# A change to a kernel

A Trainium2 kernel in Tile for eight cores. Each change is traced through the code before it is run; then its result is given, and at the end why.

## The inputs

From the reference program:

~~~python
kernel_name = 'mk_vit_tower_postln_d1_tok_img256_r4_fcc871'
~~~

The reference program's inputs, by name, type and shape, before any split over the cores:

~~~text
x: bfloat16 [8, 64, 128, 64]
L0_tok_W: bfloat16 [64, 1152]
L0_attn_Q: bfloat16 [8, 64, 64]
L0_attn_E: bfloat16 [8, 64, 64]
L0_ffn_Wr: bfloat16 [64, 8]
L0_ffn_br: bfloat16 [8]
L0_ffn_W1: bfloat16 [8, 64, 64]
L0_ffn_b1: bfloat16 [8, 64]
L0_ffn_g1: bfloat16 [8, 64]
L0_ffn_be1: bfloat16 [8, 64]
L0_ffn_m1: bfloat16 [8, 64]
L0_ffn_v1: bfloat16 [8, 64]
L0_ffn_W2: bfloat16 [8, 64, 64]
L0_ffn_b2: bfloat16 [8, 64]
L0_ffn_g2: bfloat16 [8, 64]
L0_ffn_be2: bfloat16 [8, 64]
L0_ffn_m2: bfloat16 [8, 64]
L0_ffn_v2: bfloat16 [8, 64]
L0_ffn_Wo: bfloat16 [8, 64, 64]
L0_ffn_bo: bfloat16 [8, 64]
~~~

## The kernel

This version passes the check below. Lines that stand in the diff are not repeated here, as marked.

~~~python
import ml_dtypes
import numpy as np
from concourse import bass, mybir
BF = mybir.dt.bfloat16
F32 = mybir.dt.float32
AF = mybir.ActivationFunctionType
OP = mybir.AluOpType
AX = mybir.AxisListType
LN_EPS = 1e-5
BN_EPS = 1e-3
def input_shard_spec():
# ... lines 12 to 345 stand in the diff
                OP.mult,
            )
            ev2 = T([128, 8, 256], name=f"ev2_{hf}")
            with tc.collective(replica_groups=G, shared_outs=[ev2[:]], sems=1, stream=f"out{hf}") as cc:
                (recv,) = cc.sems
                cc.remote_dma_broadcast_einops(ev2[:], o[:], remote_sem=recv, repeat="R p f -> S p R f")
                cc.wait_inc(recv, 16, acquire=[ev2[:]])
            for b in range(4):
                eng = nc.sync if b % 2 == 0 else nc.scalar
                eng.dma_start(out=ov[hf, b], in_=ev2[b * 32 : b * 32 + 32, :, :])
~~~

## The check

Each version is built for the chip and then run in the instruction-level simulator with its race detector on. The run must end, and the outputs must be finite and agree with the reference within bounds. A version can fail by a data race, a semaphore race, a deadlock, NaN or inf, wrong values, a read of memory that it has not written, or a refusal by the build. The simulator fills memory that was never written with NaN and refuses most reads of bytes that still belong to an earlier tile. Tile gives a tile its slot at its first write; tiles of one tag take their slots in the order in which the code first writes them, while other ready work may be reordered; a deadlock over slots is found when the kernel is built. The race detector takes semaphore waits and drains, with what follows from them, as order. Queue order serves between TensorE's matmuls and transposes, except in the row-tile case below; on another engine it does not order a compute instruction's write after an earlier compute instruction's read, whatever the distance. It also counts as data races, when nothing orders them, two engines on one PSUM bank and 32-partition quadrant, reads included; two matmuls from different row tiles of one tiling mode into one bank and quadrant; and two Pool instructions in which different Q7 cores both read or both write the same 16 partitions, the cores being counted from each operand's start partition. A wait on an engine's compute instruction covers its earlier compute instructions. Most reads of SBUF or PSUM bytes last written under another tensor's name are refused, padding included.

## Change 1, to the kernel above

~~~diff
--- before.py
+++ after.py
@@ -12,334 +12,409 @@
     return {"x": (None, None, None, ("core_a", "core_b", "hbm"))}
 def _consts():
     eye = np.eye(128)
+    e64 = np.eye(64)
     half = np.arange(128) // 64
     same = (half[:, None] == half[None, :]).astype(np.float64)
-    cen = eye - same / 64
-    ones = same / 64
+    cen64 = e64 - 1.0 / 64
+    f = np.concatenate([np.arange(9), np.arange(9)])
+    p = np.arange(16)
+    ang = 2 * np.pi * f[:, None] * p[None, :] / 16
+    dft = np.where(np.arange(18)[:, None] < 9, np.cos(ang), -np.sin(ang)) / 4
+    d4 = np.zeros((128, 64))
+    for ob in range(4):
+        for a in range(2):
+            for q in range(8):
+                d4[ob * 18 : ob * 18 + 18, ob * 16 + q * 2 + a] = dft[:, a * 8 + q]
+    ii = np.concatenate([e64, e64], axis=0)
+    c1 = np.concatenate([d4, ii, ii, eye], axis=1)
     u = np.arange(128) % 64
     mask = (u[:, None] <= np.arange(64)[None, :]).astype(np.float64)
     em = np.zeros((128, 4, 8))
     for g in range(4):
         em[:64, g, 2 * g] = 1
         em[64:, g, 2 * g + 1] = 1
-    big = np.concatenate([eye, cen, ones, mask, em.reshape(128, 32)], axis=1)
+    c2 = np.concatenate([mask, np.concatenate([cen64, cen64], 0) / 2, same * (np.eye(128) * 0 + 1) / 64, np.concatenate([cen64, cen64], 0), em.reshape(128, 32)], axis=1)
     sel8 = np.zeros((8, 4, 128))
-    sel4 = np.zeros((8, 4, 128))
     for g in range(4):
         sel8[2 * g, g, :64] = 1
         sel8[2 * g + 1, g, 64:] = 1
-        sel4[g, g, :] = 1
-    small = np.concatenate([sel8.reshape(8, 512), sel4.reshape(8, 512), np.full((8, 128), 8.0)], axis=1)
-    f = np.arange(9)[:, None]
-    p = np.arange(16)[None, :]
-    ang = 2 * np.pi * f * p / 16
-    dft = np.concatenate([np.cos(ang), -np.sin(ang)], axis=0) / 4
+    c3 = np.concatenate([sel8.reshape(8, 512), np.full((8, 128), 8.0)], axis=1)
     lt = np.zeros((8, 128, 8))
     for pid in range(8):
         lt[pid, :, :pid] = 1
     b = lambda a: np.ascontiguousarray(a.astype(ml_dtypes.bfloat16))
-    return b(big), b(small), b(dft), np.ascontiguousarray(lt.astype(np.float32))
+    return b(c1), b(c2), b(c3), b(lt)
 def kernel(tc, ins, outs):
     nc = tc.nc
     out = outs[0]
     G = [list(range(8))]
-    big_np, small_np, dft_np, lt_np = _consts()
-    big_d = nc.inline_tensor(big_np, name="c_big")
-    small_d = nc.inline_tensor(small_np, name="c_small")
-    dft_d = nc.inline_tensor(dft_np, name="c_dft")
+    c1_np, c2_np, c3_np, lt_np = _consts()
+    c1_d = nc.inline_tensor(c1_np, name="c_one")
+    c2_d = nc.inline_tensor(c2_np, name="c_two")
+    c3_d = nc.inline_tensor(c3_np, name="c_three")
     lt_d = nc.inline_tensor(lt_np, name="c_lt")
-    pid = nc.sync.partition_id()
-    with tc.sbuf_pool(name="sb", bufs=1) as sb, tc.psum_pool(name="ps", bufs=8) as pp:
+    with (
+        tc.sbuf_pool(name="sb", bufs=1) as sb,
+        tc.psum_pool(name="ps", bufs=8) as pp,
+        tc.manual_schedule(engines={mybir.EngineType.PE}),
+    ):
         cnt = [0]
         def T(shape, dt=BF, name=None):
             return sb.tile(shape, dt, name=name)
         def P(shape=(128, 512), dt=F32):
             cnt[0] += 1
             return pp.tile(list(shape), dt, name=f"ps{cnt[0]}", tag="ps")
-        mm = nc.tensor.matmul
-        w18 = T([18, 64, 2, 64], name="w18")
-        w_in = ins["L0_tok_W"].rearrange("o (k c) -> k o c", k=18)
-        nc.sync.dma_start(out=w18[:, :, 0, :], in_=w_in)
-        nc.scalar.dma_start(out=w18[:, :, 1, :], in_=w_in)
-        dft = T([18, 16], name="dft")
-        nc.scalar.dma_start(out=dft[:], in_=dft_d[:, :])
+        def mm(o, lhsT, rhs, start=True, stop=True, skip=False):
+            return nc.tensor.matmul(o, lhsT=lhsT, rhs=rhs, start=start, stop=stop, skip_group_check=skip)
+        def flat(ap):
+            n = len(ap.shape) - 1
+            names = " ".join("abcdef"[:n])
+            return ap.rearrange(f"p {names} -> p ({names})")
+        v, s, gps = nc.vector, nc.scalar, nc.gpsimd
+        H = [slice(0, 64), slice(64, 128)]
+        w16 = T([72, 16, 2, 64], name="w16")
+        W = ins["L0_tok_W"].rearrange("(oo ob) (k c) -> (ob k) oo c", ob=4, k=18)
+        nc.sync.dma_start(out=w16[:, 0:8, 0, :], in_=W[:, 0:8])
+        nc.scalar.dma_start(out=w16[:, 8:16, 0, :], in_=W[:, 8:16])
+        c1 = T([128, 320], name="c1")
+        nc.sync.dma_start(out=c1[:], in_=c1_d[:, :])
+        d4, ii, dup, ident = c1[0:72, 0:64], c1[:, 64:128], c1[:, 64:192], c1[:, 192:320]
         xs = T([128, 4, 136, 8], name="xs")
-        xr = ins["x"].rearrange("(b h) c t v -> (h c) b (t v)", h=2) if False else None
         xin = ins["x"].rearrange("(b h) c t v -> b (h c) (t v)", h=2)
         for b4 in range(4):
-            eng = nc.sync if b4 % 2 == 0 else nc.scalar
-            eng.dma_start(out=xs[:, b4, 0:128, :].rearrange("p t v -> p (t v)"), in_=xin[b4])
-        big = T([128, 480], name="big")
-        nc.sync.dma_start(out=big[:], in_=big_d[:, :])
-        ident, cen, ones = big[:, 0:128], big[:, 128:256], big[:, 256:384]
-        mask = big[:, 384:448]
-        emask = big[:, 448:480].rearrange("p (g e) -> p g e", g=4)
-        lt = T([128, 8], F32, name="lt")
+            eng = nc.scalar if b4 % 2 == 0 else nc.sync
+            eng.dma_start(out=flat(xs[:, b4, 0:128, :]), in_=xin[b4])
+        qd = T([128, 8, 64], name="qd")
+        q_in = ins["L0_attn_Q"].rearrange("h i j -> i h j")
+        nc.sync.dma_start(out=qd[H[0]], in_=q_in)
+        nc.sync.dma_start(out=qd[H[1]], in_=q_in)
+        e_n = T([64, 8, 2, 64], name="e_n")
+        nc.sync.dma_start(out=e_n[:, :, 0, :], in_=ins["L0_attn_E"].rearrange("h i j -> i h j"))
+        c2 = T([128, 352], name="c2")
+        nc.sync.dma_start(out=c2[:], in_=c2_d[:, :])
+        mask, cen_h, ones, cen2 = c2[:, 0:64], c2[:, 64:128], c2[:, 128:256], c2[:, 256:320]
+        emask = c2[:, 320:352].rearrange("p (g e) -> p g e", g=4)
+        lt = T([128, 8], name="lt")
+        pid = nc.sync.partition_id()
         nc.sync.dma_start(out=lt[:], in_=lt_d[bass.ds(pid, 1), :, :].rearrange("o p r -> (o p) r"))
-        qb = T([128, 8, 128], name="qb")
-        e_n = T([64, 8, 2, 64], name="e_n")
-        eb = T([128, 8, 128], name="eb")
+        w1s = T([128, 8, 64], name="w1s")
+        w1_in = ins["L0_ffn_W1"].rearrange("e d h -> d e h")
+        nc.sync.dma_start(out=w1s[H[0]], in_=w1_in)
+        nc.sync.dma_start(out=w1s[H[1]], in_=w1_in)
         w2b = T([128, 4, 128], name="w2b")
-        wb = T([128, 16, 128], name="wb")
-        for t in (wb, qb, eb, w2b):
-            nc.gpsimd.memset(t[:], 0.0)
-        q_in = ins["L0_attn_Q"].rearrange("h i j -> i h j")
-        nc.sync.dma_start(out=qb[0:64, :, 0:64], in_=q_in)
-        nc.scalar.dma_start(out=qb[64:128, :, 64:128], in_=q_in)
-        e_in = ins["L0_attn_E"].rearrange("h i j -> i h j")
-        nc.sync.dma_start(out=e_n[:, :, 0, :], in_=e_in)
-        nc.scalar.dma_start(out=e_n[:, :, 1, :], in_=e_in)
+        w2_in = ins["L0_ffn_W2"].rearrange("(g e) h k -> e h g k", e=2)
+        wo = T([128, 4, 64], name="wo")
         names = ["b1", "g1", "be1", "m1", "v1", "b2", "g2", "be2", "m2", "v2"]
         vec = T([40, 128], name="vec")
         for i, n in enumerate(names):
-            nc.gpsimd.dma_start(out=vec[4 * i : 4 * i + 4, :], in_=ins["L0_ffn_" + n].rearrange("(g e) h -> g (e h)", g=4))
-        w1s = T([128, 8, 64], name="w1s")
-        w1_in = ins["L0_ffn_W1"].rearrange("e d h -> d e h")
-        nc.sync.dma_start(out=w1s[0:64], in_=w1_in)
-        nc.scalar.dma_start(out=w1s[64:128], in_=w1_in)
-        w2_in = ins["L0_ffn_W2"].rearrange("(g e) h k -> e h g k", e=2)
-        nc.sync.dma_start(out=w2b[0:64, :, 0:64], in_=w2_in[0])
-        nc.scalar.dma_start(out=w2b[64:128, :, 64:128], in_=w2_in[1])
-        wo = T([128, 4, 64], name="wo")
-        nc.sync.dma_start(out=wo[:], in_=ins["L0_ffn_Wo"].rearrange("(g e) k d -> (e k) g d", e=2))
+            gps.dma_start(out=vec[4 * i : 4 * i + 4, :], in_=ins["L0_ffn_" + n].rearrange("(g e) h -> g (e h)", g=4))
         wr = T([128, 8], name="wr")
-        nc.gpsimd.dma_start(out=wr[0:64, :], in_=ins["L0_ffn_Wr"][:, :])
-        nc.gpsimd.dma_start(out=wr[64:128, :], in_=ins["L0_ffn_Wr"][:, :])
+        gps.dma_start(out=wr[H[0], :], in_=ins["L0_ffn_Wr"][:, :])
+        gps.dma_start(out=wr[H[1], :], in_=ins["L0_ffn_Wr"][:, :])
         br = T([1, 8], name="br")
-        nc.gpsimd.dma_start(out=br[:], in_=ins["L0_ffn_br"].rearrange("(o e) -> o e", o=1))
+        gps.dma_start(out=br[:], in_=ins["L0_ffn_br"].rearrange("(o e) -> o e", o=1))
         bo = T([8, 64], name="bo")
-        nc.gpsimd.dma_start(out=bo[:], in_=ins["L0_ffn_bo"][:, :])
-        small = T([8, 1152], name="small")
-        nc.gpsimd.dma_start(out=small[:], in_=small_d[:, :])
-        sel8 = small[:, 0:512].rearrange("p (g m) -> p g m", g=4)
-        eights = small[0:1, 1024:1152]
+        gps.dma_start(out=bo[:], in_=ins["L0_ffn_bo"][:, :])
+        c3 = T([8, 640], name="c3")
+        gps.dma_start(out=c3[:], in_=c3_d[:, :])
+        sel8 = c3[:, 0:512].rearrange("p (g m) -> p g m", g=4)
+        eights = c3[0:1, 512:640]
+        s.preload_act_table_set("natural_log_exp_and_others")
+        warm = T([128, 512], name="warm")
+        v.memset(warm[:], 0.0)
         eps_ln = T([128, 1], F32, name="eps_ln")
         eps_bn = T([128, 1], F32, name="eps_bn")
-        nc.vector.memset(eps_ln[:], LN_EPS)
-        nc.vector.memset(eps_bn[:], BN_EPS)
-        stb = T([128, 8, 128], name="stb")
-        gb0 = T([128, 4, 128], name="gb0")
-        nc.vector.memset(stb[:], 0.0)
-        nc.vector.memset(gb0[:], 0.0)
+        v.memset(eps_ln[:], LN_EPS)
+        v.memset(eps_bn[:], BN_EPS)
+        g0b = T([128, 4, 2, 128], name="g0b")
+        v.memset(g0b[:], 0.0)
+        mblk = T([128, 4, 128], name="mblk")
+        v.memset(mblk[:], 0.0)
+        v.memset(w2b[:], 0.0)
+        nc.sync.dma_start(out=w2b[H[0], :, 0:64], in_=w2_in[0])
+        nc.sync.dma_start(out=w2b[H[1], :, 64:128], in_=w2_in[1])
+        nc.sync.dma_start(out=wo[:], in_=ins["L0_ffn_Wo"].rearrange("(g e) k d -> (e k) g d", e=2))
+        wps = P()
+        for i in range(5):
+            mm(wps[:], warm[:, 0:128], warm[:])
+        wt2 = T([128, 16, 16, 4], name="wt2")
         for ib in range(2):
-            wp = P()
-            for o in range(32):
-                src = w18[:, ib * 32 + o].rearrange("k d c -> k (d c)")
-                mm(wp[:, o * 16 : o * 16 + 16], lhsT=src, rhs=dft[:], start=True, stop=True)
-            wv = wp[:].rearrange("c (o p) -> c p o", o=32)
-            nc.vector.tensor_copy(wb[0:64, :, ib * 32 : ib * 32 + 32], wv[0:64])
-            nc.scalar.copy(wb[64:128, :, 64 + ib * 32 : 64 + ib * 32 + 32], wv[64:128])
-        ht = T([128, 4, 128], name="ht")
+            v.tensor_copy(w16[:, ib * 8 : ib * 8 + 8, 1, :], w16[:, ib * 8 : ib * 8 + 8, 0, :])
+            wp = P((128, 8, 64))
+            for o in range(8):
+                mm(wp[:, o, :], flat(w16[:, ib * 8 + o]), d4)
+            dst = wt2[:, :, ib * 8 : ib * 8 + 8, :]
+            src = wp[:].rearrange("c oo (ob qa) -> c qa oo ob", ob=4)
+            if ib == 0:
+                v.tensor_copy(dst, src)
+            else:
+                s.copy(dst, src)
+        for i in range(3):
+            mm(wps[:], warm[:, 0:128], warm[:])
+        zs = T([128, 2, 4, 128], name="zs")
+        sn = T([128, 4, 2, 64], name="sn")
         for b4 in range(4):
-            nc.gpsimd.tensor_copy(xs[:, b4, 128:136, :], xs[:, b4, 127:128, :].to_broadcast([128, 8, 8]))
-            tk = P((128, 128))
-            for p in range(16):
-                rhs = xs[:, b4, p : p + 121 : 8, :]
-                mm(tk[:], lhsT=wb[:, p, :], rhs=rhs, start=p == 0, stop=p == 15)
-            tv = tk[:].rearrange("p (n v) -> p v n", n=16)
-            nc.scalar.copy(ht[:, b4, :].rearrange("p (v n) -> p v n", n=16), tv)
-            ts = tk[:].rearrange("p (n s v) -> p s v n", n=16, s=2)
-            for s in range(2):
-                x = b4 * 2 + s
-                nc.vector.tensor_copy(stb[0:64, x, 0:64].rearrange("p (v n) -> p v n", n=16), ts[0:64, s])
-                nc.vector.tensor_copy(stb[64:128, x, 64:128].rearrange("p (v n) -> p v n", n=16), ts[64:128, s])
-        snb = T([128, 8, 128], name="snb")
-        for i in range(2):
-            sp = P()
-            for k in range(4):
-                mm(sp[:, k * 128 : k * 128 + 128], lhsT=stb[:, i * 4 + k, :], rhs=ident, start=True, stop=True)
-            nc.scalar.copy(snb[:, i * 4 : i * 4 + 4, :].rearrange("p x j -> p (x j)"), sp[:])
+            v.tensor_copy(xs[:, b4, 128:136, :], xs[:, b4, 127:128, :].to_broadcast([128, 8, 8]))
+            zt = [P((128, 17, 8)) for _ in range(2)]
+            for q in range(8):
+                for hf in range(2):
+                    mm(zt[hf][:], wt2[H[hf], 2 * q : 2 * q + 2].rearrange("c a oo ob -> c (a oo ob)"), xs[H[hf], b4, q : q + 129 : 8, :], start=q == 0, stop=q == 7)
+            for hf in range(2):
+                for a in range(2):
+                    dst = zs[H[a], hf, b4, :].rearrange("p (v n) -> p v n", n=16)
+                    src = zt[hf][H[a], a : a + 16, :].rearrange("p n v -> p v n")
+                    (v.tensor_copy if hf == 0 else s.copy)(dst, src)
+            if b4 % 2 == 1:
+                sp = P((128, 2, 2, 64))
+                for bb in range(2):
+                    for hf in range(2):
+                        mm(sp[:, bb, hf, :], zs[:, hf, b4 - 1 + bb, :], ii)
+                (v.tensor_copy if b4 == 1 else s.copy)(flat(sn[:, b4 - 1 : b4 + 1]), flat(sp[:]))
+        st2 = T([128, 2, 512], name="st2")
+        for hf in range(2):
+            dp = P()
+            mm(dp[:], dup, flat(zs[:, hf]))
+            (v.tensor_copy if hf == 0 else s.copy)(st2[:, hf, :], dp[:])
+        gp = P((128, 4, 64))
+        for b4 in range(4):
+            for hf in range(2):
+                mm(gp[H[hf], b4, :], sn[:, b4, hf, :], sn[:, b4, hf, :])
         gc = T([128, 4, 64], name="gc")
-        g0b = T([128, 4, 128], name="g0b")
-        gp0 = P()
-        gp = P()
-        for b4 in range(4):
-            x = 2 * b4
-            mm(gp0[:, b4 * 128 : b4 * 128 + 128], lhsT=snb[:, x, :], rhs=snb[:, x, :], start=True, stop=True)
-        for b4 in range(4):
-            for s in range(2):
-                x = 2 * b4 + s
-                mm(gp[:, b4 * 128 : b4 * 128 + 128], lhsT=snb[:, x, :], rhs=snb[:, x, :], start=b4 == 0 and s == 0, stop=s == 1, skip_group_check=True)
-        gpv = gp[:].rearrange("p (b j) -> p b j", b=4)
-        nc.vector.tensor_copy(gc[0:64], gpv[0:64, :, 0:64])
-        nc.scalar.copy(gc[64:128], gpv[64:128, :, 64:128])
-        nc.vector.tensor_copy(g0b[:].rearrange("p b j -> p (b j)"), gp0[:])
+        v.tensor_copy(flat(gc[:]), flat(gp[:]))
+        v.tensor_copy(e_n[:, :, 1, :], e_n[:, :, 0, :])
+        ep = P()
+        for h in range(8):
+            mm(ep[:, h * 64 : h * 64 + 64], flat(e_n[:, h]), cen2[0:64, :])
+        evv = ep[:].rearrange("p (hp h2 i) -> p h2 hp i", h2=2, hp=4)
+        et = T([128, 2, 4, 64], name="et")
+        s.copy(et[:], evv)
+        epair = T([128, 4, 64], name="epair")
+        for h2 in range(2):
+            gps.tensor_copy(epair[H[h2]], et[H[h2], h2])
+        qtp = P((128, 4, 64))
+        for hp in range(4):
+            mm(qtp[:, hp, :], flat(qd[0:64, 2 * hp : 2 * hp + 2, :]), ident[0:64, 0:64])
+        qt = T([128, 4, 64], name="qt")
+        s.copy(flat(qt[:]), flat(qtp[:]))
+        qs = T([128, 4, 2, 512], name="qs")
+        def queries(hp):
+            for hf in range(2):
+                qp = P()
+                mm(qp[:], flat(qd[H[hf], 2 * hp : 2 * hp + 2, :]), st2[H[hf], hf, :])
+                s.copy(qs[:, hp, hf, :], qp[:])
+        queries(0)
+        queries(1)
+        ysb = T([128, 4, 2, 4, 64], name="ysb")
+        for bp in range(2):
+            yb = [P((128, 2, 4, 64)) for _ in range(2)]
+            for bb in range(2):
+                for hf in range(2):
+                    for h2 in range(2):
+                        mm(yb[hf][H[h2], bb], gc[H[hf], bp * 2 + bb, :], flat(et[H[hf], h2]))
+            for hf in range(2):
+                for bb in range(2):
+                    pass
+                dst = ysb[:, :, hf, bp * 2 : bp * 2 + 2, :].rearrange("p hp b i -> p b hp i")
+                (v.tensor_copy if hf == 0 else s.copy)(dst, yb[hf][:])
+        queries(2)
+        queries(3)
+        mp = P((128, 4, 64))
+        for hp in range(4):
+            for hf in range(2):
+                mm(mp[H[hf]], qt[:, hp, :], flat(ysb[:, hp, hf]), start=hp == 0, stop=hp == 3, skip=True)
+        mc = T([128, 256], name="mc")
+        v.tensor_copy(mc[:], flat(mp[:]))
         every = T([128, 8, 256], name="every")
         with tc.collective(replica_groups=G, shared_outs=[every[:]], sems=1, stream="gram") as cc:
             (recv,) = cc.sems
-            cc.remote_dma_broadcast_einops(every[:], gc[:].rearrange("p b j -> p (b j)"), remote_sem=recv, repeat="R p f -> S p R f")
+            cc.remote_dma_broadcast_einops(every[:], mc[:], remote_sem=recv, repeat="R p f -> S p R f")
             cc.wait_inc(recv, 16, acquire=[every[:]])
-        qs = T([128, 8, 512], name="qs")
-        for h in range(8):
-            qp = P()
-            mm(qp[:], lhsT=qb[:, h, :], rhs=ht[:].rearrange("p b t -> p (b t)"), start=True, stop=True)
-            if h % 2 == 0:
-                nc.scalar.copy(qs[:, h, :], qp[:])
-            else:
-                nc.vector.tensor_copy(qs[:, h, :], qp[:])
-        at = T([128, 8, 512], name="at")
-        for x in range(8):
-            ap_ = P()
-            mm(ap_[:], lhsT=stb[:, x, :], rhs=qs[:, :, x * 64 : x * 64 + 64], start=True, stop=True)
-            nc.vector.tensor_tensor(
-                at[:, x, :].rearrange("p (h t) -> p h t", h=8),
-                ap_[:].rearrange("p (h t) -> p h t", h=8),
-                mask.unsqueeze(1).to_broadcast([128, 8, 64]),
-                OP.mult,
-            )
-        ep = P()
-        for h in range(8):
-            mm(ep[:, h * 64 : h * 64 + 64], lhsT=e_n[:, h].rearrange("i d j -> i (d j)"), rhs=cen[0:64, 0:64], start=True, stop=True)
-        ev = ep[:].rearrange("p (h i) -> p h i", h=8)
-        nc.vector.tensor_copy(eb[0:64, :, 0:64], ev[0:64])
-        nc.scalar.copy(eb[64:128, :, 64:128], ev[64:128])
+        g0p = P((128, 4, 2, 64))
+        for b4 in range(4):
+            for hf in range(2):
+                for h2 in range(2):
+                    mm(g0p[H[h2], b4, hf, :], sn[0:64, b4, hf, :], sn[0:64, b4, hf, :])
+        for h2 in range(2):
+            v.tensor_copy(g0b[H[h2], :, :, h2 * 64 : h2 * 64 + 64], g0p[H[h2]])
+        at = T([128, 2, 2, 2, 512], name="at")
+        for hf in range(2):
+            for bp in range(2):
+                ab = [P((128, 2, 4, 64)) for _ in range(2)]
+                for bb in range(2):
+                    for sub in range(2):
+                        c0 = (bp * 2 + bb) * 128 + sub * 64
+                        for h2 in range(2):
+                            mm(ab[h2][H[sub], bb], st2[H[h2], hf, c0 : c0 + 64], qs[H[h2], :, hf, c0 : c0 + 64])
+                for h2 in range(2):
+                    v.tensor_tensor(
+                        at[:, hf, bp, h2, :].rearrange("p (x t) -> p x t", t=64),
+                        ab[h2][:].rearrange("p b h t -> p (b h) t"),
+                        mask.unsqueeze(1).to_broadcast([128, 8, 64]),
+                        OP.mult,
+                    )
         vt = T([128, 10, 4], F32, name="vt")
         vp = P((128, 40))
-        mm(vp[:], lhsT=vec[:], rhs=ident[0:40, 0:40], start=True, stop=True)
-        nc.vector.tensor_copy(vt[:].rearrange("p a g -> p (a g)"), vp[:])
-        lnv = T([128, 2, 4], F32, name="lnv")
+        mm(vp[:], vec[:], ident[0:40, 0:40])
+        s.copy(flat(vt[:]), vp[:])
         sv = T([128, 2, 4], F32, name="sv")
         tv_ = T([128, 2, 4], F32, name="tv_")
         for l in range(2):
-            B, Gm, Be, M, V = (vt[:, 5 * l + k, :] for k in range(5))
-            nc.scalar.activation(lnv[:, l, :], V, AF.Ln, bias=eps_bn[:])
-            nc.scalar.activation(sv[:, l, :], lnv[:, l, :], AF.Exp, scale=-0.5)
-            nc.gpsimd.tensor_mul(sv[:, l, :], sv[:, l, :], Gm)
-            nc.gpsimd.tensor_sub(tv_[:, l, :], B, M)
-            nc.gpsimd.tensor_mul(tv_[:, l, :], tv_[:, l, :], sv[:, l, :])
-            nc.gpsimd.tensor_add(tv_[:, l, :], tv_[:, l, :], Be)
+            Bb, Gm, Be, M, V = (vt[:, 5 * l + k, :] for k in range(5))
+            s.activation(sv[:, l, :], V, AF.Ln, bias=eps_bn[:])
+            s.activation(sv[:, l, :], sv[:, l, :], AF.Exp, scale=-0.5)
+            gps.tensor_mul(sv[:, l, :], sv[:, l, :], Gm)
+            gps.tensor_sub(tv_[:, l, :], Bb, M)
+            gps.tensor_mul(tv_[:, l, :], tv_[:, l, :], sv[:, l, :])
+            gps.tensor_add(tv_[:, l, :], tv_[:, l, :], Be)
         nt2 = T([128, 4], F32, name="nt2")
-        nc.gpsimd.tensor_scalar_mul(nt2[:], tv_[:, 1, :], -1.0)
-        s2bf = T([128, 4], name="s2bf")
-        nc.vector.tensor_copy(s2bf[:], sv[:, 1, :])
+        gps.tensor_scalar_mul(nt2[:], tv_[:, 1, :], -1.0)
         s2d = T([128, 4, 128], name="s2d")
         for g in range(4):
-            nc.gpsimd.tensor_scalar_mul(s2d[:, g, :], ident, sv[:, 1, g : g + 1])
+            gps.tensor_scalar_mul(s2d[:, g, :], ident, sv[:, 1, g : g + 1])
+        onesf = T([128, 128], name="onesf")
+        gps.memset(onesf[:], 1.0)
+        s2p = P()
+        mm(s2p[:], onesf[:], flat(s2d[:]))
         w2s = T([128, 4, 128], name="w2s")
-        onesf = T([128, 128], name="onesf")
-        nc.gpsimd.memset(onesf[:], 1.0)
-        s2p = P()
-        mm(s2p[:], lhsT=onesf[:], rhs=s2d[:].rearrange("p g k -> p (g k)"), start=True, stop=True)
-        nc.vector.tensor_tensor(w2s[:].rearrange("p g k -> p (g k)"), s2p[:], w2b[:].rearrange("p g k -> p (g k)"), OP.mult)
+        v.tensor_tensor(flat(w2s[:]), s2p[:], flat(w2b[:]), OP.mult)
         wom = T([128, 4], F32, name="wom")
-        nc.vector.tensor_reduce(wom[:], wo[:], AX.X, OP.add)
-        nc.gpsimd.tensor_scalar_mul(wom[:], wom[:], 1.0 / 64)
+        v.tensor_reduce(wom[:], wo[:], AX.X, OP.add)
+        v.tensor_scalar_mul(wom[:], wom[:], 1.0 / 64)
         woc = T([128, 4, 64], name="woc")
-        nc.vector.tensor_tensor(woc[:], wo[:], wom[:].unsqueeze(2).to_broadcast([128, 4, 64]), OP.subtract)
+        gps.tensor_tensor(woc[:], wo[:], wom[:].unsqueeze(2).to_broadcast([128, 4, 64]), OP.subtract)
         t2b = T([128, 4, 8], name="t2b")
-        nc.vector.tensor_tensor(t2b[:], emask, tv_[:, 1, :].unsqueeze(2).to_broadcast([128, 4, 8]), OP.mult)
+        gps.tensor_tensor(t2b[:], emask, tv_[:, 1, :].unsqueeze(2).to_broadcast([128, 4, 8]), OP.mult)
         cv = P((8, 64))
         for g in range(4):
-            mm(cv[:], lhsT=t2b[:, g, :], rhs=woc[:, g, :], start=g == 0, stop=g == 3)
+            mm(cv[:], t2b[:, g, :], woc[:, g, :], start=g == 0, stop=g == 3)
         bom = T([8, 1], F32, name="bom")
-        nc.vector.tensor_reduce(bom[:], bo[:], AX.X, OP.add)
-        nc.gpsimd.tensor_scalar_mul(bom[:], bom[:], -1.0 / 64)
+        v.tensor_reduce(bom[:], bo[:], AX.X, OP.add)
+        v.tensor_scalar_mul(bom[:], bom[:], -1.0 / 64)
         cvec = T([8, 64], name="cvec")
-        nc.vector.scalar_tensor_tensor(cvec[:], bo[:], bom[:], cv[:], OP.add, OP.add)
+        v.scalar_tensor_tensor(cvec[:], bo[:], bom[:], cv[:], OP.add, OP.add)
         mi = T([128, 8, 128], name="mi")
         for r in range(8):
-            nc.gpsimd.tensor_scalar_mul(mi[:, r, :], ident, lt[:, r : r + 1])
-        pf = P((128, 256))
+            gps.tensor_tensor(mi[:, r, :], ident, lt[:, r : r + 1].to_broadcast([128, 128]), OP.mult)
+        bt = T([128, 4, 2, 512], name="bt")
+        h1 = T([128, 512], name="h1")
+        for bp in range(2):
+            bbk = [[P((128, 2, 4, 64)) for _ in range(2)] for _ in range(2)]
+            for hf in range(2):
+                for bb in range(2):
+                    for sub in range(2):
+                        for h2 in range(2):
+                            mm(bbk[hf][sub][H[h2], bb], sn[H[sub], bp * 2 + bb, hf, :], at[H[sub], hf, bp, h2, bb * 256 : bb * 256 + 256], start=bb == 0, stop=sub == 0, skip=True)
+            for hf in range(2):
+                for bb in range(2):
+                    c0 = (bp * 2 + bb) * 128 + 64
+                    mm(bbk[hf][1][:, bb], g0b[:, bp * 2 + bb, hf, :], qs[:, :, hf, c0 : c0 + 64], start=False, stop=True, skip=True)
+            for hf in range(2):
+                for sub in range(2):
+                    dst = bt[:, :, hf, :].rearrange("p hp (b sb t) -> p sb b hp t", sb=2, b=4)[:, sub, bp * 2 : bp * 2 + 2]
+                    (v.tensor_copy if hf == 0 else s.copy)(dst, bbk[hf][sub][:])
+        pf = P((128, 4, 64))
         for r in range(8):
-            mm(pf[:], lhsT=mi[:, r, :], rhs=every[:, r, :], start=r == 0, stop=r == 7)
-        pv = pf[:].rearrange("p (b j) -> p b j", b=4)
-        nc.vector.tensor_copy(gb0[0:64, :, 0:64], pv[0:64])
-        nc.scalar.copy(gb0[64:128, :, 64:128], pv[64:128])
-        gb1 = T([128, 4, 128], name="gb1")
-        nc.vector.tensor_tensor(gb1[:], gb0[:], g0b[:], OP.add)
-        bt = T([128, 8, 512], name="bt")
-        h1 = T([128, 512], name="h1")
-        for hb in range(2):
-            for x in range(hb * 4, hb * 4 + 4):
-                b4, s = divmod(x, 2)
-                bp = P()
-                mm(bp[:], lhsT=snb[:, x, :], rhs=at[:, x, :], start=True, stop=False)
-                mm(bp[:], lhsT=(gb1 if s else gb0)[:, b4, :], rhs=qs[:, :, x * 64 : x * 64 + 64], start=False, stop=True)
-                dst = bt[:, :, x * 64 : x * 64 + 64]
-                src = bp[:].rearrange("p (h t) -> p h t", h=8)
-                if x % 2 == 0:
-                    nc.scalar.copy(dst, src)
-                else:
-                    nc.vector.tensor_copy(dst, src)
-            c0 = hb * 256
+            mm(flat(pf[:]), mi[:, r, :], every[:, r, :], start=r == 0, stop=r == 7)
+        v.tensor_copy(mblk[H[0], :, 0:64], pf[H[0]])
+        v.tensor_copy(mblk[H[1], :, 64:128], pf[H[1]])
+        yps = []
+        for bp in range(2):
+            c0 = bp * 256
             yp = P((128, 256))
-            mm(yp[:], lhsT=cen, rhs=ht[:].rearrange("p b t -> p (b t)")[:, c0 : c0 + 256], start=True, stop=False)
-            for h in range(8):
-                mm(yp[:], lhsT=eb[:, h, :], rhs=bt[:, h, c0 : c0 + 256], start=False, stop=h == 7)
-            sq = T([128, 256], name=f"sq{hb}")
-            nc.scalar.activation(sq[:], yp[:], AF.Square)
+            yps.append(yp)
+            for hf in range(2):
+                mm(yp[H[hf], :], cen_h, st2[:, hf, c0 : c0 + 256], start=True, stop=False, skip=True)
+            for hp in range(4):
+                for hf in range(2):
+                    mm(yp[H[hf], :], epair[:, hp, :], bt[:, hp, hf, c0 : c0 + 256], start=False, stop=False, skip=True)
+            for bb in range(2):
+                for hf in range(2):
+                    b4 = bp * 2 + bb
+                    mm(yp[H[hf], bb * 128 : bb * 128 + 128], mblk[:, b4, hf * 64 : hf * 64 + 64], st2[:, hf, b4 * 128 : b4 * 128 + 128], start=False, stop=bb == 1, skip=True)
+        for bp in range(2):
+            yp = yps[bp]
+            c0 = bp * 256
+            sq = T([128, 256], name=f"sq{bp}")
+            s.activation(sq[:], yp[:], AF.Square)
             vp1 = P((128, 256))
-            mm(vp1[:], lhsT=ones, rhs=sq[:], start=True, stop=True)
-            lv = T([128, 256], F32, name=f"lv{hb}")
-            nc.scalar.activation(lv[:], vp1[:], AF.Ln, bias=eps_ln[:])
-            rs = T([128, 256], F32, name=f"rs{hb}")
-            nc.scalar.activation(rs[:], lv[:], AF.Exp, scale=-0.5)
-            nc.vector.tensor_tensor(h1[:, c0 : c0 + 256], yp[:], rs[:], OP.mult)
+            mm(vp1[:], ones, sq[:])
+            lv = T([128, 256], F32, name=f"lv{bp}")
+            s.activation(lv[:], vp1[:], AF.Ln, bias=eps_ln[:])
+            rs = T([128, 256], F32, name=f"rs{bp}")
+            s.activation(rs[:], lv[:], AF.Exp, scale=-0.5)
+            v.tensor_tensor(h1[:, c0 : c0 + 256], yp[:], rs[:], OP.mult)
+        a1 = T([128, 2, 4, 512], name="a1")
+        h2t = T([128, 2, 4, 512], name="h2t")
+        def layer1(g):
+            zp = [P() for _ in range(2)]
+            for hf in range(2):
+                mm(zp[hf][:], flat(w1s[H[hf], 2 * g : 2 * g + 2, :]), h1[H[hf], :])
+            for hf in range(2):
+                s.activation(a1[:, hf, g, :], zp[hf][:], AF.Relu, bias=tv_[:, 0, g : g + 1], scale=sv[:, 0, g : g + 1])
+        def layer2(hf, g):
+            zp = P()
+            mm(zp[:], w2s[:, g, :], a1[:, hf, g, :])
+            v.scalar_tensor_tensor(
+                h2t[:, hf, g, :].rearrange("p (b t) -> p b t", b=4),
+                zp[:].rearrange("p (b t) -> p b t", b=4),
+                nt2[:, g : g + 1],
+                wbc[:, g, :].unsqueeze(1).to_broadcast([128, 4, 128]),
+                OP.max,
+                OP.mult,
+            )
         lg = P((128, 8))
-        mm(lg[:], lhsT=eights, rhs=br[:], start=True, stop=False)
+        mm(lg[:], eights, br[:], start=True, stop=False)
         for b4 in range(4):
-            mm(lg[:], lhsT=h1[:, b4 * 128 : b4 * 128 + 128], rhs=wr[:], start=False, stop=b4 == 3)
+            mm(lg[:], h1[:, b4 * 128 : b4 * 128 + 128], wr[:], start=False, stop=b4 == 3)
+        layer1(0)
         mx = T([128, 1], F32, name="mx")
-        nc.vector.tensor_reduce(mx[:], lg[:], AX.X, OP.max)
+        v.tensor_reduce(mx[:], lg[:], AX.X, OP.max)
         nmx = T([128, 1], F32, name="nmx")
-        nc.vector.tensor_scalar_mul(nmx[:], mx[:], -0.125)
+        v.tensor_scalar_mul(nmx[:], mx[:], -0.125)
         ex = T([128, 8], F32, name="ex")
         es = T([128, 1], F32, name="es")
-        nc.scalar.activation(ex[:], lg[:], AF.Exp, bias=nmx[:], scale=0.125, accum_out=es[:])
+        s.activation(ex[:], lg[:], AF.Exp, bias=nmx[:], scale=0.125, accum_out=es[:])
         ri = T([128, 1], F32, name="ri")
-        nc.vector.reciprocal(ri[:], es[:])
+        v.reciprocal(ri[:], es[:])
         w = T([128, 8], name="w")
-        nc.vector.tensor_scalar_mul(w[:], ex[:], ri[:])
+        v.tensor_scalar_mul(w[:], ex[:], ri[:])
         wtp = P((8, 128))
-        mm(wtp[:], lhsT=w[:], rhs=ident, start=True, stop=True)
+        mm(wtp[:], w[:], ident)
         wt = T([8, 128], name="wt")
-        nc.vector.tensor_copy(wt[:], wtp[:])
+        v.tensor_copy(wt[:], wtp[:])
+        layer1(1)
+        wbp = P((128, 4, 128))
+        for g in range(4):
+            mm(wbp[:, g, :], sel8[:, g, :], wt[:])
+        wbc = T([128, 4, 128], name="wbc")
+        v.tensor_copy(flat(wbc[:]), flat(wbp[:]))
         wtl = T([8, 4, 4, 32], name="wtl")
-        nc.vector.tensor_copy(wtl[:], wt[:].rearrange("e (t l) -> e l t", l=4).unsqueeze(2).to_broadcast([8, 4, 4, 32]))
-        wbp = P()
-        for g in range(4):
-            mm(wbp[:, g * 128 : g * 128 + 128], lhsT=sel8[:, g, :], rhs=wt[:], start=True, stop=True)
-        wbc = T([128, 4, 128], name="wbc")
-        nc.scalar.copy(wbc[:].rearrange("p g t -> p (g t)"), wbp[:])
-        a1 = T([128, 2, 4, 512], name="a1")
-        h2 = T([128, 2, 4, 512], name="h2")
+        gps.tensor_copy(wtl[:], wt[:].rearrange("e (t l) -> e l t", l=4).unsqueeze(2).to_broadcast([8, 4, 4, 32]))
+        for hf in range(2):
+            for g in range(4):
+                layer2(hf, g)
+                if hf == 0 and g < 2:
+                    layer1(g + 2)
         ov = out.rearrange("(b f) (r th l) d -> f b th r (l d)", f=2, r=8, l=4)
         for hf in range(2):
-            ph = slice(64 * hf, 64 * hf + 64)
-            for g in range(4):
-                zp = P()
-                mm(zp[:], lhsT=w1s[ph, 2 * g : 2 * g + 2, :].rearrange("p e h -> p (e h)"), rhs=h1[ph, :], start=True, stop=True)
-                nc.scalar.activation(a1[:, hf, g, :], zp[:], AF.Relu, bias=tv_[:, 0, g : g + 1], scale=sv[:, 0, g : g + 1])
-            for g in range(4):
-                zp = P()
-                mm(zp[:], lhsT=w2s[:, g, :], rhs=a1[:, hf, g, :], start=True, stop=True)
-                nc.vector.scalar_tensor_tensor(
-                    h2[:, hf, g, :].rearrange("p (b t) -> p b t", b=4),
-                    zp[:].rearrange("p (b t) -> p b t", b=4),
-                    nt2[:, g : g + 1],
-                    wbc[:, g, :].unsqueeze(1).to_broadcast([128, 4, 128]),
-                    OP.max,
-                    OP.mult,
-                )
+            ph = H[hf]
             yp = P((128, 256))
             for l in range(4):
-                yo = yp[:, l * 64 : l * 64 + 64]
-                wl = wtl[:, l].rearrange("e b t -> e (b t)")
-                mm(yo, lhsT=wl, rhs=cvec[:], start=l == 0, stop=False, skip_group_check=True)
+                mm(yp[:, l * 64 : l * 64 + 64], flat(wtl[:, l]), cvec[:], start=l == 0, stop=False, skip=True)
             for l in range(4):
-                yo = yp[:, l * 64 : l * 64 + 64]
-                mm(yo, lhsT=h1[ph, :].rearrange("p (m l) -> p l m", l=4)[:, l, :], rhs=cen[ph, 64 * hf : 64 * hf + 64], start=False, stop=False, skip_group_check=True)
+                mm(yp[:, l * 64 : l * 64 + 64], h1[ph, :].rearrange("p (m l) -> p l m", l=4)[:, l, :], cen2[ph, :], start=False, stop=False, skip=True)
+            for l in range(4):
                 for g in range(4):
-                    mm(yo, lhsT=h2[:, hf, g, :].rearrange("p (m l) -> p l m", l=4)[:, l, :], rhs=woc[:, g, :], start=False, stop=g == 3, skip_group_check=True)
+                    mm(yp[:, l * 64 : l * 64 + 64], h2t[:, hf, g, :].rearrange("p (m l) -> p l m", l=4)[:, l, :], woc[:, g, :], start=False, stop=g == 3, skip=True)
             sq = T([128, 256], F32, name=f"sq2_{hf}")
-            nc.scalar.activation(sq[:], yp[:], AF.Square)
+            s.activation(sq[:], yp[:], AF.Square)
             vs = T([128, 4], F32, name=f"vs{hf}")
-            nc.vector.tensor_reduce(vs[:], sq[:].rearrange("p (l d) -> p l d", l=4), AX.X, OP.add)
-            nc.scalar.activation(vs[:], vs[:], AF.Ln, bias=eps_ln[:], scale=1.0 / 64)
+            v.tensor_reduce(vs[:], sq[:].rearrange("p (l d) -> p l d", l=4), AX.X, OP.add)
+            s.activation(vs[:], vs[:], AF.Ln, bias=eps_ln[:], scale=1.0 / 64)
             rs = T([128, 4], F32, name=f"rs2_{hf}")
-            nc.scalar.activation(rs[:], vs[:], AF.Exp, scale=-0.5)
+            s.activation(rs[:], vs[:], AF.Exp, scale=-0.5)
             o = T([128, 256], name=f"o{hf}")
-            nc.vector.tensor_tensor(
+            v.tensor_tensor(
                 o[:].rearrange("p (l d) -> p l d", l=4),
                 yp[:].rearrange("p (l d) -> p l d", l=4),
                 rs[:].unsqueeze(2).to_broadcast([128, 4, 64]),
~~~

### Trace

1. Hunks in order.
 - Constants: repacked into `c1` [128,320], `c2` [128,352], `c3` [8,640]; `lt` becomes bf16.
 - Context: `tc.manual_schedule(engines={mybir.EngineType.PE})` keeps TensorE in code order; new helpers `mm`, `flat`, `H`.
 - Loads: `w16`, `qd`, `e_n`, `w1s`, `w2b`, `wo`; zeroed `g0b`, `mblk`.
 - Tokens: `wps` warm-up, `wt2`, `zt`, `zs`, `sn`, `st2`.
 - Gram: `gp`, `gc`, `et`, `epair`, `qt`, `qs`, `yb`, `ysb`, `mp`; the collective now sends `mc`.
 - Attention: `g0p`, `ab`, `at`, `bbk`, `bt`, `pf`, `mblk`, `yps`.
 - Experts: `layer1`, `layer2`, `wbc` and `wtl` reordered; the output sums regrouped by `l`.

2. Constant widths. `c1` is 64+64+64+128 = 320, so `dup = c1[:, 64:192]` is `ii` twice and `ident` starts at 192. `c2` is 64+64+128+64+32 = 352, matching the slices at 64, 128, 256 and 320. `c3` is 512+128. `d4` uses rows 0 to 71, and `c1[0:72, 0:64]` takes exactly those.

3. Token weights. `w16[..., 1, :]` is filled by `v.tensor_copy` from the loaded half before `flat(w16[:, ib * 8 + o])`, a 72 by 128 stationary operand. `wp` is 8×64 fp32, one 2 KiB bank. Column order `ob*16 + q*2 + a` matches `(ob qa)`, and the two copies fill all of `wt2`.

4. Does the patch slice overrun `xs`? For q=0, `q : q + 129 : 8` gives rows 0,8,…,128, 17 rows. For q=7 it gives 7,…,135, with 136 rows allocated, and rows 128–135 come from the `to_broadcast` copy. `zt` is 17×8 = 136 columns. Row half `a` needs position n+a, which is `zt[hf][H[a], a : a + 16, :]`; `ii` then adds the two halves. Token n gets taps 0–7 from a=0 and 8–15 from a=1, as needed.

5. Are two row tiles put into one bank and quadrant? The Trainium skill says that different row tiles must not hit one bank at the same time. Each place with 64-row operands:
 - `zt[hf]` takes only rows `H[hf]`;
 - `queries` makes a fresh `qp` per `hf`;
 - `yb[hf]` takes only rows `H[hf]`, with h2 choosing the column half;
 - `ab[h2]` takes only rows `H[h2]`, with `sub` choosing the column half;
 - `g0p` always reads rows 0–63;
 - `bbk[hf][sub]` takes only rows `H[sub]`;
 - `layer1` uses `zp[hf]`.
 The indices separate them in every trip.

6. `bbk[hf][1]` later receives a K=128 matmul with `g0b` after K=64 ones at row 64. That is another tiling mode, and the rule names row tiles of one mode. The earlier version's output bank also mixed K=8, K=64 and K=128 for hf=1. TensorE is kept in code order, and matmuls start and complete in program order by the skill's PSUM and TensorE pages.

7. Written bits. For `bbk[hf][sub][H[h2], bb]`, bb=0 has `start=True`, clearing the bank in two quadrants; bb=1 has `start=False` on columns 256–511, whose bits are clear, so it overwrites. The h2 halves lie in different quadrants, so neither clears the other. `g0b` then adds on set bits. `mp[H[hf]]` starts at hp=0 for each half, likewise separate. `yp[H[hf], :]` starts on all 256 columns, and later matmuls add.

8. In `yp`, the bb=0 columns end with `stop=False`; only `stop=bb == 1` closes. Is the sum then incomplete? `last_mm` has no effect on hardware, every matmul of this group carries `skip=True`, and the later bb=1 matmul in the same region and half carries the stop. The values are complete; the treatment of `stop=False` rests on `skip_group_check`.

9. Algebra of the global term. `qt` holds Q transposed, `yb` forms G·Eᵀ·cen, and `mp` = Σ Q·G·Eᵀ·cen with rows as input channels. `pf` sums `every[:, r, :]` for r below the core's id through `mi`. `mblk[H[hf], :, hf*64…]` holds half `hf`, with zeros elsewhere from the memset, so the K=128 product with the duplicated `st2` picks one copy. `cen_h` is cen/2, correct for the duplicated channels. The sub=1 block adds the first 64 tokens through `g0p` on `sn[0:64, ...]`, matching the old `gb1 if s else gb0`.

10. Layout of `at`: `(x t)` with x = (b h), so `bb * 256` selects four hp by 64 t. `bt`'s view `(b sb t)` with `sub` and `bp * 2 : bp * 2 + 2` is [128,2,4,64], the shape of `bbk`. All of `bt` is written over bp, hf and sub before `yp` reads it.

11. Slots. Eight PSUM buffers, TensorE in order. `wps` stays live over two `wp`, a total of three. Each `bp` opens four `bbk`, and their copies need no later matmul. `pf` waits for the collective, whose source `mc` needs only earlier matmuls. Two `yps`, then `vp1`, `lg`, two `zp`, `wtp`: each reader depends on earlier TensorE work, `wbc` being written before `layer2`. Can the ninth tile wait on a later matmul? At the widest point the blocking tiles number fewer than eight, so no cycle appears.

12. Engines on one bank. `zt`, `yb`, `bbk` are split between VectorE and ScalarE by tile, hence by bank. `pf`, `g0p` are read by VectorE alone; `yp`, `lg` are read by both engines as before, with Tile serializing same-bank accesses.

13. Pool. `epair[H[h2]]` from `et[H[h2], h2]`: for h2=1 the cores count from partition 64, so core 0 serves 64–79. No other Pool instruction touches `et` or `epair`, and the two copies use disjoint partitions, so these two do not collide with each other. `woc`, `t2b`, `mi`, `wtl` read SBUF only, so Pool's ban on PSUM holds.

14. Unwritten reads. `g0b`, `mblk`, `w2b`, `warm` are memset before use, and `w2b`'s loads overwrite blocks after the memset. `wps` is never read. `sv` is written by Ln and rewritten in place by Exp, ordered by Tile. SBUF growth is small.

15. Numerics. `zs` rounds both token halves to bf16 before they are added, and `mc` rounds the product instead of the Gram matrix. These cost about one more bf16 rounding each, and layer norm follows.

16. Forecast: no fault was found. The riskiest access is the 64-row pairs accumulating into `bbk`, closed by the bank index in `bbk[hf][sub][H[h2], bb]`, one row tile per bank. What remains open is the half-closed `yp` group and the added rounding. A pass is expected.

Verdict before the run: it passes the check (chance of passing: 75 in 100).

### Result

The version passed the check.

## Why change 1 passed

A near version read memory that it had not written, or went out of bounds:

~~~text
concourse.bass_interp.WorkerFailure: Worker process crashed during simulation: 1 (exit code 1), 2 (exit code 1), 3 (exit code 1), 4 (exit code 1), 5 (exit code 1), 6 (exit code 1), 8 (exit code 1)
Worker 1 raised ValueError: w16_102: access pattern [[8192, 7], [128, 64], [1, 64]] at element offset 73728, with 2-byte elements, spans bytes [0, 16256) of each partition, counted from the tensor's first byte there, but the tensor's bytes there are [0, 2048). On trn2 a run past the end does not wrap into the next partition: it lands on whatever is allocated after the tensor in the same one. Keep the access inside the tensor, or allocate one tensor that covers the whole range
[cut]
~~~

From that version to this one:

~~~diff
--- before.py
+++ after.py
@@ -17,16 +17,15 @@
     same = (half[:, None] == half[None, :]).astype(np.float64)
     cen64 = e64 - 1.0 / 64
-    f = np.concatenate([np.arange(9), np.arange(1, 8)])
+    f = np.concatenate([np.arange(9), np.arange(9)])
     p = np.arange(16)
     ang = 2 * np.pi * f[:, None] * p[None, :] / 16
-    dft = np.where(np.arange(16)[:, None] < 9, np.cos(ang), -np.sin(ang)) / 4
-    d8 = np.zeros((128, 128))
-    for k in range(16):
-        for ob in range(8):
-            for a in range(2):
-                for q in range(8):
-                    d8[k * 8 + ob, ob * 16 + q * 2 + a] = dft[k, a * 8 + q]
+    dft = np.where(np.arange(18)[:, None] < 9, np.cos(ang), -np.sin(ang)) / 4
+    d4 = np.zeros((128, 64))
+    for ob in range(4):
+        for a in range(2):
+            for q in range(8):
+                d4[ob * 18 : ob * 18 + 18, ob * 16 + q * 2 + a] = dft[:, a * 8 + q]
     ii = np.concatenate([e64, e64], axis=0)
-    c1 = np.concatenate([d8, ii, ii, eye], axis=1)
+    c1 = np.concatenate([d4, ii, ii, eye], axis=1)
     u = np.arange(128) % 64
     mask = (u[:, None] <= np.arange(64)[None, :]).astype(np.float64)
@@ -74,14 +73,11 @@
         v, s, gps = nc.vector, nc.scalar, nc.gpsimd
         H = [slice(0, 64), slice(64, 128)]
-        w16 = T([128, 8, 2, 64], name="w16")
-        W = ins["L0_tok_W"]
-        for eng, lo, kk, p0 in ((nc.sync, 0, 9, 0), (nc.scalar, 640, 7, 72)):
-            for k in range(0, 1):
-                src = W[:, lo : lo + kk * 64].rearrange("(ob oo) (k c) -> k ob oo c", ob=8, k=kk)
-                dst = w16[p0 : p0 + kk * 8, :, 0, :]
-                eng.dma_start(out=dst.rearrange("(k ob) oo c -> k ob oo c", k=kk), in_=src)
-        c1 = T([128, 384], name="c1")
+        w16 = T([72, 16, 2, 64], name="w16")
+        W = ins["L0_tok_W"].rearrange("(oo ob) (k c) -> (ob k) oo c", ob=4, k=18)
+        nc.sync.dma_start(out=w16[:, 0:8, 0, :], in_=W[:, 0:8])
+        nc.scalar.dma_start(out=w16[:, 8:16, 0, :], in_=W[:, 8:16])
+        c1 = T([128, 320], name="c1")
         nc.sync.dma_start(out=c1[:], in_=c1_d[:, :])
-        d8, ii, dup, ident = c1[:, 0:128], c1[:, 128:192], c1[:, 128:256], c1[:, 256:384]
+        d4, ii, dup, ident = c1[0:72, 0:64], c1[:, 64:128], c1[:, 64:192], c1[:, 192:320]
         xs = T([128, 4, 136, 8], name="xs")
         xin = ins["x"].rearrange("(b h) c t v -> b (h c) (t v)", h=2)
@@ -142,12 +138,12 @@
         for i in range(5):
             mm(wps[:], warm[:, 0:128], warm[:])
-        wt2 = T([128, 16, 8, 8], name="wt2")
-        v.tensor_copy(w16[:, :, 1, :], w16[:, :, 0, :])
+        wt2 = T([128, 16, 16, 4], name="wt2")
         for ib in range(2):
-            wp = P((128, 4, 128))
-            for o in range(4):
-                mm(wp[:, o, :], flat(w16[:, ib * 4 + o]), d8)
-            dst = wt2[:, :, :, ib * 4 : ib * 4 + 4]
-            src = wp[:].rearrange("c oo (ob qa) -> c qa ob oo", ob=8)
+            v.tensor_copy(w16[:, ib * 8 : ib * 8 + 8, 1, :], w16[:, ib * 8 : ib * 8 + 8, 0, :])
+            wp = P((128, 8, 64))
+            for o in range(8):
+                mm(wp[:, o, :], flat(w16[:, ib * 8 + o]), d4)
+            dst = wt2[:, :, ib * 8 : ib * 8 + 8, :]
+            src = wp[:].rearrange("c oo (ob qa) -> c qa oo ob", ob=4)
             if ib == 0:
                 v.tensor_copy(dst, src)
@@ -163,5 +159,5 @@
             for q in range(8):
                 for hf in range(2):
-                    mm(zt[hf][:], wt2[H[hf], 2 * q : 2 * q + 2].rearrange("c a ob oo -> c (a ob oo)"), xs[H[hf], b4, q : q + 129 : 8, :], start=q == 0, stop=q == 7)
+                    mm(zt[hf][:], wt2[H[hf], 2 * q : 2 * q + 2].rearrange("c a oo ob -> c (a oo ob)"), xs[H[hf], b4, q : q + 129 : 8, :], start=q == 0, stop=q == 7)
             for hf in range(2):
                 for a in range(2):
~~~

The place most likely to break was the load of `w16`, because the token weights are regrouped as they enter SBUF. Here `w16 = T([72, 16, 2, 64], name="w16")` gets its partitions from `(ob k)`, 4×18 = 72, and each load slices only the free axis: `w16[:, 0:8, 0, :]` and `w16[:, 8:16, 0, :]`. The destination therefore walks partitions in dim 0 alone.

The near version wrote through `dst.rearrange("(k ob) oo c -> k ob oo c", k=kk)`, which splits partitions over two dims. The message fits its second load: row 8×2×64 = 1024 elements (2048 bytes), offset 73728 = 72×1024 (`p0` 72), outer step 8192 = 8 partitions, count 7. The next dim, `ob`, steps one row, 1024 = 8×128 elements, so it joins `oo` (8 steps of 128) in the printed `[128, 64]`, one run of 8×8 = 64 steps of 128; `[1, 64]` is `c`. That run spans 63×128+64 = 8128 elements, 16256 bytes, against 2048.

The Trainium skill's DMA page gives the deciding rule: an SBUF operand takes its partition from dim 0, and later steps run on inside that partition. The message reports the second half. `d4[ob * 18 : ob * 18 + 18, ...]` matches the new (ob k) order, and `wt2`'s `(a oo ob)` restores channel order.

On a chip. No chip run of this version is shown, and a pass in the simulator leaves that open.

The trace in hindsight. The forecast was right. Steps 2 and 3 came nearest: they checked `d4` and the stationary operand against 72 rows, but passed over how the load's destination steps partitions, the near version's fault. Step 13 holds where it says that no other Pool instruction touches `et` or `epair`: no other printed Pool line names them. Step 12's "`yp`, `lg` are read by both engines" holds: `lg` by `tensor_reduce` and `activation`. Step 11 guessed: "fewer than eight" was never added up. Step 8 leaned on the unseen treatment of `stop=False`; the pass settles that doubt for build and simulator, and step 15's rounding doubt for these inputs. Step 5's list of "each place with 64-row operands" is incomplete: it leaves out `ep` and `qtp`, which read rows 0–63 only, and the output `yp`, whose 64-row operands come from `H[hf]` alone; its conclusion stands. Step 14's "SBUF growth is small" is false: the tiles take less SBUF than before, chiefly because `w18` took 16 KiB of each partition and `w16` takes 4 KiB. Step 15 is false where it says that `mc` rounds the product "instead of the Gram matrix": `gc` is still bf16, and `ysb` rounds once more before `mc`.

To carry over. When a DMA regroups a tensor into SBUF, check that the SBUF-side access pattern steps partitions in dim 0 alone; put the split of rows on the DRAM side, and match the constant that multiplies it.
